# A change to a kernel

A Trainium2 kernel in raw Bass. Each change is traced through the code before it is run; then its result is given, and at the end why.

## The inputs

From the reference program:

~~~python
kernel_name = 'mk_lm_tower_d1_tok_ids512_r4_daef56'
~~~

The reference program's inputs, by name, type and shape:

~~~text
x: int32 [16, 256]
fside_BS_position: float32 [16, 256]
L0_tok_embeddings: float32 [3072, 128]
L0_tok_centers: float32 [3072]
L0_tok_log_variances: float32 [3072]
L0_attn_W_DQ: float32 [128, 64]
L0_attn_W_UQ: float32 [64, 256]
L0_attn_W_QR: float32 [64, 256]
L0_attn_W_DKV: float32 [128, 128]
L0_attn_W_UK: float32 [128, 64]
L0_attn_W_UV: float32 [128, 128]
L0_attn_W_KR: float32 [128, 64]
L0_attn_W_VR: float32 [128, 512]
L0_attn_W_O: float32 [512, 128]
L0_attn_q_ln_w: float32 [64]
L0_attn_kv_ln_w: float32 [128]
L0_attn_q_head_norm_w: float32 [64]
L0_attn_k_head_norm_w: float32 [64]
L0_ffn_w1: float32 [64, 128, 256]
L0_ffn_b1: float32 [64, 256]
L0_ffn_w2: float32 [64, 256, 128]
L0_ffn_b2: float32 [64, 128]
L0_ffn_router_w: float32 [128, 64]
L0_ffn_router_b: float32 [64]
~~~

## The kernel

This version passes the check below. Parts that the changes do not touch are left out, as marked.

~~~python
from contextlib import ExitStack
import numpy as np
import concourse.bass as bass
from concourse import mybir
F32 = mybir.dt.float32
F32R = mybir.dt.float32r
I32 = mybir.dt.int32
ACT = mybir.ActivationFunctionType
ALU = mybir.AluOpType
AX = mybir.AxisListType
P = 128
BATCH, SEQ, DIM = 16, 256, 128
TOKENS = BATCH * SEQ
TILES = TOKENS // P
CENTERS = 3072
CHUNKS = CENTERS // P
TOPK = 10
CHR_JUMP = 2.0
HEADS, KV, HD, DN, DR = 8, 2, 64, 32, 32
GROUP = HEADS // KV
LQ, LKV = 64, 128
EXPERTS, HIDDEN, ACTIVE = 64, 256, 42
DROPPED = EXPERTS - ACTIVE
RMS_EPS = 1e-6
LN_EPS = 1e-5
# ... lines 26 to 34 stand in the diff
def after(eng, sem, value):
    if not isinstance(value, int) or value > 0:
        eng.wait_ge(sem, value)
def hold(eng, sem, value):
    eng.wait_ge(sem, value)
    if not isinstance(value, int):
        eng.nop(nofuse=True)
def chained(eng, sem, done):
    count = [done]
    def link(instruction):
        instruction.then_inc(sem, 1)
        count[0] = count[0] + 1
        hold(eng, sem, count[0])
    return link
def in_pairs(eng, step, n, body=2):
    for t in range(body):
        step(t, t)
# ... lines 52 to 100 stand in the diff
        def sem(name):
            return ctx.enter_context(nc.semaphore(name))
        tok_rows = sb("tok_rows", [TILES, P], I32)
# ... lines 104 to 181 stand in the diff
            dve.tensor_copy(tok_f[:], tok_rows[:]).then_inc(posf, 1)
            dve.wait_ge(posf, 1)
            dve.scalar_tensor_tensor(out=abs_rows[:], in0=tok_f[:], scalar=CHR_JUMP, in1=pos_rows[:],
# ... lines 185 to 242 stand in the diff
        chosen = sem("chosen")
        turned = sem("turned")
# ... lines 245 to 324 stand in the diff
                    pe.wait_ge(copied, t * PARTS + (k + 1))
                    for c in range(PC):
# ... lines 327 to 339 stand in the diff
        x_t = sb("x_t", [P, 2, P])
        junk = sb("junk", [P, LQ + LKV])
        ps_x = ctx.enter_context(nc.psum_tensor("ps_x", [P, 2, 512], F32))
        ps_c = ctx.enter_context(nc.psum_tensor("ps_c", [P, 2, 512], F32))
        var_eps = sem("var_eps")
        rooted = sem("p_rooted")
        rstd_ready = sem("rstd_ready")
        normed = sem("normed")
        turned = sem("p_turned")
        x_copied = sem("x_copied")
        projected = sem("projected")
        c_copied = sem("c_copied")
        squared = sem("p_squared")
        block = ctx.enter_context(nc.Block(name="project"))
        @block.scalar
        def _(act):
            act.wait_ge(var_eps, 1)
            act.activation(root[:], shifted[:], ACT.Sqrt).then_inc(rooted, 1)
            def latents(t, b):
                act.wait_ge(projected, t + 1)
                act.activation(c_raw[:, t, :], ps_c[:, b, 0:C_COLS], ACT.Copy).then_inc(c_copied, 1)
                act.wait_ge(c_copied, t + 1)
                after(act, squared, t)
                act.activation(junk[:, C_Q:C_KV], c_raw[:, t, C_Q:C_KV], ACT.Square, accum_out=ss[:, t, 0:1])
                act.activation(junk[:, C_KV:C_KR], c_raw[:, t, C_KV:C_KR], ACT.Square, accum_out=ss[:, t, 1:2]
                               ).then_inc(squared, 1)
            def step(t, b):
                act.wait_ge(turned, t + 1)
                act.activation(x_t[:, b, :], ps_x[:, b, 0:P], ACT.Copy).then_inc(x_copied, 1)
                if not isinstance(t, int) or t >= 1:
                    latents(t - 1, 1 - b)
            in_pairs(act, step, TILES)
            latents(TILES - 1, 1)
# ... lines 373 to 378 stand in the diff
            def add_residual(t):
                dve.wait_ge(c_copied, t + 1)
                dve.tensor_tensor(h[:, t, :], h[:, t, :], c_raw[:, t, C_RES:C_COLS], ALU.add)
            def step(t, b):
                after(dve, turned, t - 1)
                dve.tensor_scalar(xn[:, b, :], h[:, t, :], mv[:, t, 0:1], rstd[:, bass.ds(t, 1)], ALU.subtract,
                                  ALU.mult).then_inc(normed, 1)
                if not isinstance(t, int) or t >= 2:
                    add_residual(t - 2)
            in_pairs(dve, step, TILES)
            add_residual(TILES - 2)
# ... lines 390 to 399 stand in the diff
                after(pe, x_copied, t - 1)
                pe.transpose(ps_x[:, b, 0:P], xn[:, b, :], ident[:]).then_inc(turned, 1)
                if not isinstance(t, int) or t >= 1:
                    product(t - 1, 1 - b)
            in_pairs(pe, step, TILES)
            product(TILES - 1, 1)
def heads(nc, ident, w_q, w_kv, cos2, sin2, c_raw, ss, qk, v_all, hs):
    with ExitStack() as ctx:
        def sb(name, shape, dt=F32):
            return ctx.enter_context(nc.sbuf_tensor(name, shape, dt))
        def sem(name):
            return ctx.enter_context(nc.semaphore(name))
        mean_sq = sb("mean_sq", [P, 2, TILES])
        root = sb("h_root", [P, 2, TILES])
        rms = sb("rms", [P, 2, TILES])
        cn = sb("cn", [P, 2, LQ + LKV])
        c_t = sb("c_t", [P, 2, 2 * P])
        turned_cos = sb("turned_cos", [P, NH, DR])
        turned_sin = sb("turned_sin", [P, NH, DR])
        sq = sb("sq", [P, NH, HD])
        ps_ct = ctx.enter_context(nc.psum_tensor("ps_ct", [P, 2, 512], F32))
        ps_q = ctx.enter_context(nc.psum_tensor("ps_q", [P, 2, 512], F32))
        ps_kv = ctx.enter_context(nc.psum_tensor("ps_kv", [P, 2, 512], F32))
# ... lines 423 to 426 left out
        turned = sem("c_turned")
# ... lines 428 to 431 left out
        block = ctx.enter_context(nc.Block(name="heads"))
        half = DR // 2
        @block.scalar
        def _(act):
            act.wait_ge(mean_ready, 2)
            act.activation(root[:], mean_sq[:], ACT.Sqrt).then_inc(rooted, 1)
            def copy_out(t, b):
                act.wait_ge(projected, t + 1)
                act.activation(qk[:, t, 0:HEADS, :], ps_q[:, b, :].rearrange("p (n d) -> p n d", d=HD), ACT.Copy)
                act.activation(qk[:, t, HEADS:NH, 0:DN], ps_kv[:, b, 0:KV * DN].rearrange("p (n d) -> p n d", d=DN),
                               ACT.Copy)
                act.activation(v_all[:, t, :], ps_kv[:, b, KV * DN:KV * (DN + HD)], ACT.Copy)
                act.activation(qk[:, t, HEADS:NH, DN:HD], c_raw[:, t, C_KR:C_RES].rearrange("p (n d) -> p n d", d=DR),
                               ACT.Copy).then_inc(out_copied, 1)
            def step(t, b):
                act.wait_ge(turned, t + 1)
                act.activation(c_t[0:LQ, b, 0:P], ps_ct[0:LQ, b, 0:P], ACT.Copy)
                act.activation(c_t[:, b, P:2 * P], ps_ct[:, b, P:2 * P], ACT.Copy).then_inc(c_copied, 1)
                if not isinstance(t, int) or t >= 1:
                    copy_out(t - 1, 1 - b)
# ... lines 452 to 454 left out
        def _(dve):
# ... lines 456 to 459 left out
            dve.reciprocal(rms[:], root[:]).then_inc(rms_ready, 1)
            dve.wait_ge(rms_ready, 1)
            def rope(t, b):
                dve.wait_ge(out_copied, t + 1)
                link = chained(dve, rope_step, t * 3)
                x = qk[:, t, :, DN:HD]
                cos = cos2[:, b:b + 1, :].broadcast_to([P, NH, DR])
                sin = sin2[:, b:b + 1, :].broadcast_to([P, NH, DR])
# ... lines 468 to 474 left out
            def step(t, b):
                after(dve, turned, t - 1)
                dve.tensor_scalar(cn[:, b, 0:LQ], c_raw[:, t, C_Q:C_KV], rms[:, 0, bass.ds(t, 1)], None, ALU.mult)
                dve.tensor_scalar(cn[:, b, LQ:], c_raw[:, t, C_KV:C_KR], rms[:, 1, bass.ds(t, 1)], None, ALU.mult
                                  ).then_inc(normed, 1)
                if not isinstance(t, int) or t >= 2:
                    rope(t - 2, b)
# ... lines 482 to 485 left out
        def _(pe):
            def product(t, b):
# ... lines 488 to 493 left out
            def step(t, b):
                pe.wait_ge(normed, t + 1)
                if not isinstance(t, int) or t >= 2:
                    hold(pe, c_copied, t - 1)
                pe.transpose(ps_ct[0:LQ, b, 0:P], cn[:, b, 0:LQ], ident[:])
                pe.transpose(ps_ct[:, b, P:2 * P], cn[:, b, LQ:], ident[:]).then_inc(turned, 1)
                if not isinstance(t, int) or t >= 1:
                    product(t - 1, 1 - b)
            in_pairs(pe, step, TILES)
            product(TILES - 1, 1)
def attend(nc, h, ident, causal, w_out, k_scale, qk, v_all, hs, mv):
    UNITS = 2 * BATCH
    with ExitStack() as ctx:
        def sb(name, shape, dt=F32):
            return ctx.enter_context(nc.sbuf_tensor(name, shape, dt))
        def sem(name):
            return ctx.enter_context(nc.semaphore(name))
# ... lines 511 to 524 left out
        ps_s = ctx.enter_context(nc.psum_tensor("ps_s", [P, HEADS, SEQ], F32))
        ps_p = ctx.enter_context(nc.psum_tensor("ps_p", [P, HEADS, P], F32))
        ps_qy = ctx.enter_context(nc.psum_tensor("ps_qy", [P, GROUP, P], F32))
        ps_ko = ctx.enter_context(nc.psum_tensor("ps_ko", [P, GROUP, P], F32))
# ... lines 529 to 547 left out
        block = ctx.enter_context(nc.Block(name="attend"))
# ... lines 549 to 552 left out
        def _(act):
# ... lines 554 to 561 left out
            def copy_o(u):
                act.wait_ge(mixed, u + 1)
                act.activation(o_t[:], ps_ko[:], ACT.Copy).then_inc(o_copied, 1)
            def exps(u, r):
                keys = (r % 2 + 1) * P
                act.wait_ge(max_ready, u + 1)
                for n in range(HEADS):
                    last = act.activation(sm[:, r, n, 0:keys], sm[:, r, n, 0:keys], ACT.Exp,
                                          bias=neg_max[:, r, n:n + 1], accum_out=rowsum[:, r, n:n + 1])
                last.then_inc(exp_done, 1)
            def step(u, r):
                copy_qk(u, r)
                if not isinstance(u, int) or u >= 2:
                    copy_o(u - 2)
                exps(u, r)
# ... lines 577 to 580 left out
        def _(pool):
            pool.wait_ge(rms_ready, 1)
            def norm_qk(u, r):
# ... lines 584 to 588 left out
                pool.tensor_copy(v_s[:, s, q, :], v_all[:, u, :]).then_inc(qk_normed, 1)
# ... lines 590 to 595 left out
            def step(u, r):
                norm_qk(u, r)
                if not isinstance(u, int) or u >= 1:
                    norm_weights(u - 1, (r - 1) % 4)
# ... lines 600 to 602 left out
        def _(dve):
            dve.tensor_scalar(mean_sq[:], hs[:], 1.0 / HD, RMS_EPS, ALU.mult, ALU.add).then_inc(mean_ready, 1)
            dve.wait_ge(rooted, 1)
            dve.reciprocal(rms[:], mean_sq[:]).then_inc(rms_ready, 1)
# ... lines 607 to 609 left out
            def invert(u, r):
                dve.wait_ge(exp_done, u + 1)
                dve.reciprocal(rinv[:, r, :], rowsum[:, r, :]).then_inc(rinv_ready, 1)
            def mask(u, r):
# ... lines 614 to 617 left out
                dve.tensor_tensor(sm[:, r, :, q * P:(q + 1) * P], ps_s[:, :, q * P:(q + 1) * P],
                                  causal[:].unsqueeze(1).broadcast_to([P, HEADS, P]), ALU.add).then_inc(masked, 1)
# ... lines 620 to 622 left out
            def add_y(u):
                link = chained(dve, mv_step, u * 2)
# ... lines 625 to 630 left out
            def step(u, r):
                old = not isinstance(u, int) or u >= 2
                if old:
                    first = blocks_before(u - 2, r)
# ... lines 635 to 650 left out
        def _(pe):
            def turn_p(u, r, count, k):
# ... lines 653 to 655 left out
                for n in range(HEADS):
                    last = pe.transpose(ps_p[:, n, :], sm[:, r, n, k * P:(k + 1) * P], ident[:])
                last.then_inc(p_turned, 1)
# ... lines 659 to 668 left out
            def mix(u, r, count):
                q, s = r % 2, r // 2 % 2
                pe.wait_ge(p_copied, count + q + 1)
                for g in range(KV):
                    for k in range(q + 1):
                        last = pe.matmul(ps_ko[g * HD:(g + 1) * HD, :, :], v_s[:, s, k, g * HD:(g + 1) * HD],
                                         p_t[:, k, g * GROUP:(g + 1) * GROUP, :], start=(k == 0), stop=(k == q))
                last.then_inc(mixed, 1)
            def score(u, r):
# ... lines 678 to 680 left out
                for j in range(GROUP):
                    for g in range(KV):
                        at = slice(g * HD, (g + 1) * HD)
                        last = pe.matmul(ps_s[:, g * GROUP + j, 0:(q + 1) * P], q_t[at, j, :],
                                         k_t[at, s, 0:(q + 1) * P], start=True, stop=True)
                last.then_inc(scored, 1)
            def project_out(u):
                pe.wait_ge(o_copied, u + 1)
                for j in range(GROUP):
                    last = pe.matmul(ps_qy[:, 0, :], o_t[:, j, :], w_out[:, j, :], start=(j == 0),
                                     stop=(j == GROUP - 1))
                last.then_inc(y_ready, 1)
            def step(u, r):
                old = not isinstance(u, int) or u >= 2
                if old:
                    first = blocks_before(u - 2, r)
# ... lines 697 to 714 left out
def route(nc, h, ident, ones_row, router_rev, router_b_rev, mv, rstd, x_hi, x_lo, comb_t):
    with ExitStack() as ctx:
        def sb(name, shape, dt=F32):
            return ctx.enter_context(nc.sbuf_tensor(name, shape, dt))
        def sem(name):
            return ctx.enter_context(nc.semaphore(name))
# ... lines 721 to 732 left out
        left = sb("left", [P, EXPERTS])
# ... lines 734 to 742 left out
        ps_c = ctx.enter_context(nc.psum_tensor("r_ps_c", [P, 2, 512], F32))
        loads = sem("r_loads")
# ... lines 745 to 748 left out
        turned = sem("r_turned")
# ... lines 750 to 761 left out
        block = ctx.enter_context(nc.Block(name="route"))
        def cols(t):
            return bass.ds(t * P, P)
        @block.sync
        def _(sp):
            sp.dma_start(rw[:], router_rev).then_inc(loads, 16)
            sp.dma_start(rb[:], router_b_rev.rearrange("(a n) -> a n", a=1)).then_inc(loads, 16)
        @block.scalar
        def _(act):
# ... lines 771 to 777 left out
            def first_exp(t, b):
                act.wait_ge(max_ready, t + 1)
                act.activation(e1[:, b, :], ps_l[:, b, 0:EXPERTS], ACT.Exp, bias=neg_max[:, b, :],
                               accum_out=s1[:, b, :]).then_inc(exp_one, 1)
# ... lines 782 to 788 left out
            def step(t, b):
                copy_x(t, b)
                if not isinstance(t, int) or t >= 2:
                    copy_pair(t - 2, b)
                first_exp(t, b)
                second_exp(t, b)
# ... lines 795 to 798 left out
        def _(pool):
            def step(t, b):
                pool.wait_ge(hi_ready, t + 1)
                pool.tensor_tensor(x_lo[:, cols(t)], x_s[:, b, :], x_hi[:, cols(t)].bitcast(F32), ALU.subtract
                                   ).then_inc(x_used, 1)
            in_pairs(pool, step, TILES)
        @block.vector
        def _(dve):
# ... lines 807 to 819 left out
            def choose(t, b):
                link = chained(dve, top_step, t * STEPS)
# ... lines 822 to 843 left out
            STEPS = 1 + 2 * 3 + 1 + 3
            norm(0, 0)
            def step(t, b):
                probabilities(t, b)
                choose(t, b)
# ... lines 849 to 870 left out
            def step(t, r):
                b = r % 2
                pe.wait_ge(normed, t + 1)
                after(pe, hi_ready, t - 1)
                pe.transpose(ps_x[:, b, 0:P], xn[:, b, :], ident[:]).then_inc(turned, 1)
                logit(t, b)
                if not isinstance(t, int) or t >= 2:
                    turn_pair(t - 2, b)
# ... lines 879 to 881 left out
def experts(nc, h, ident, pair_ident, x_hi, x_lo, comb_t, w1, b1, w2, b2_rev, out):
    LAG = 4
    STEPS = 2 * EXPERTS
    RING = LAG
# ... lines 886 to 889 left out
        def sb(name, shape, dt=F32):
            return ctx.enter_context(nc.sbuf_tensor(name, shape, dt))
        def sem(name):
            return ctx.enter_context(nc.semaphore(name))
# ... lines 894 to 908 left out
        ps_h = ctx.enter_context(nc.psum_tensor("f_ps_h", [P, 2, HC, GT], F32))
        ps_c = ctx.enter_context(nc.psum_tensor("f_ps_c", [P, 2, GT], F32))
# ... lines 911 to 927 left out
        block = ctx.enter_context(nc.Block(name="experts"))
# ... lines 929 to 934 left out
            def load(in_sweep, r):
                sp.dma_start(w_raw[:, r, 0, :], w1[in_sweep]).then_inc(w_in[r], 16)
                sp.dma_start(w_raw[:, r, 1, :].rearrange("p (c n) -> p c n", c=HC),
                             w2[in_sweep].rearrange("(c p) n -> p c n", p=P)).then_inc(w_in[r], 16)
# ... lines 939 to 1102 left out
    half = DR // 2
    inv_freq = 1.0 / 500000.0 ** (np.arange(0, DR, 2, dtype=np.float32) / DR)
    freqs = np.outer(np.arange(SEQ, dtype=np.float32), inv_freq)
    cos, sin = np.cos(freqs).astype(np.float32), np.sin(freqs).astype(np.float32)
# ... lines 1107 to 1134 left out
~~~

## The check

Each version is built for the chip and then run in the instruction-level simulator with its race detector on. The run must end, and the outputs must be finite and agree with the reference within bounds. A version can fail by a data race, a semaphore race, a deadlock, NaN or inf, wrong values, a read of memory that it has not written, or a refusal by the build. The simulator fills memory that was never written with NaN and refuses most reads of bytes that still belong to an earlier tile.

## Change 1, to the kernel above

~~~diff
--- before.py
+++ after.py
@@ -26,9 +26,13 @@
 MARK = -3.0e38
 MASKED = -1.0e30
 GT = 512
-SWEEP_TOKENS = 2 * GT
+GROUPS = 2
+SWEEP_TOKENS = GROUPS * GT
 SWEEPS = TOKENS // SWEEP_TOKENS
 WRING = 4
+PARTS = 2
+CLASSES = 4
+LOADS_OF_ATTENTION = 7 + 6 * KV + 4
 C_Q, C_KV, C_KR, C_COLS = 0, LQ, LQ + LKV, LQ + LKV + KV * DR + DIM
 C_RES = C_COLS - DIM
 NH = HEADS + KV
@@ -52,49 +56,110 @@
     with eng.Fori(1, n // body) as i:
         for b in range(body):
             step(i * body + b, b)
+def in_range(t, n):
+    return not isinstance(t, int) or 0 <= t < n
 def lm_tower(nc, tok, pos, emb, centers, logvar, w_dq, w_uq, w_qr, w_dkv, w_uk, w_uv, w_kr, w_vr, w_o,
              q_ln, kv_ln, q_hn, k_hn, w1, b1, w2, b2_rev, router_rev, router_b_rev, rope_cos, rope_sin, out):
+    comb_rows = nc.dram_tensor("comb_rows", [EXPERTS, TOKENS], F32, kind="Internal").ap()
     with ExitStack() as whole:
         def keep(name, shape, dt=F32):
             return whole.enter_context(nc.sbuf_tensor(name, shape, dt))
         h = keep("h", [P, TILES, DIM])
         ident = keep("ident", [P, P])
+        ones_row = keep("ones_row", [1, P])
         pair_ident = keep("pair_ident", [P, EXPERTS])
-        ones_row = keep("ones_row", [1, P])
-        causal = keep("causal", [P, P])
-        npos = keep("npos", [P, TILES])
-        w_latent = keep("w_latent", [P, LQ + LKV + KV * DR + DIM])
-        w_q = keep("w_q", [LQ, GROUP, KV, HD])
-        w_kv = keep("w_kv", [P, KV * DN + KV * HD])
-        w_out = keep("w_out", [P, GROUP, DIM])
-        k_scale = keep("k_scale", [P, 1])
-        cos2 = keep("cos2", [P, SEQ // P, DR])
-        sin2 = keep("sin2", [P, SEQ // P, DR])
         mv = keep("mv", [P, TILES, 2])
         rstd = keep("rstd", [P, TILES])
-        setup(nc, tok, pos, w_dq, w_uq, w_qr, w_dkv, w_uk, w_uv, w_kr, w_vr, w_o, q_ln, kv_ln, q_hn, k_hn,
-              rope_cos, rope_sin, ident, pair_ident, ones_row, causal, npos, w_latent, w_q, w_kv, w_out, k_scale,
-              cos2, sin2)
-        embed(nc, emb, centers, logvar, h, ident, npos, mv)
-        with ExitStack() as mid:
-            qk = mid.enter_context(nc.sbuf_tensor("qk", [P, TILES, HEADS + KV, HD], F32))
-            v_all = mid.enter_context(nc.sbuf_tensor("v_all", [P, TILES, KV * HD], F32))
-            ss = mid.enter_context(nc.sbuf_tensor("ss", [P, TILES, 2], F32))
-            hs = mid.enter_context(nc.sbuf_tensor("hs", [P, TILES, HEADS + KV], F32))
-            with ExitStack() as first:
-                c_raw = first.enter_context(nc.sbuf_tensor("c_raw", [P, TILES, C_COLS], F32))
-                project(nc, h, ident, w_latent, mv, rstd, c_raw, ss)
-                heads(nc, ident, w_q, w_kv, cos2, sin2, c_raw, ss, qk, v_all, hs)
-            attend(nc, h, ident, causal, w_out, k_scale, qk, v_all, hs, mv)
+        with ExitStack() as attention:
+            def part(name, shape, dt=F32):
+                return attention.enter_context(nc.sbuf_tensor(name, shape, dt))
+            w = {
+                "latent": part("w_latent", [P, C_COLS]),
+                "q": part("w_q", [LQ, GROUP, KV, HD]),
+                "kv": part("w_kv", [P, KV * DN + KV * HD]),
+                "out": part("w_out", [P, GROUP, DIM]),
+                "q_in": part("wq_in", [LQ, GROUP, KV, HD]),
+                "kv_in": part("wkv_in", [P, KV * DN + KV * HD]),
+                "vr_in": part("vr_in", [P, GROUP, KV, HD]),
+                "qln": part("qln", [LQ, 1]),
+                "kvln": part("kvln", [P, 1]),
+                "hn": part("hn", [P, 2]),
+                "k_scale": part("k_scale", [P, 1]),
+                "cos": part("cos2", [P, SEQ // P, DR]),
+                "sin": part("sin2", [P, SEQ // P, DR]),
+            }
+            causal = part("causal", [P, P])
+            w_loaded = attention.enter_context(nc.semaphore("w_loaded"))
+            with ExitStack() as tower:
+                flag = tower.enter_context(nc.sbuf_tensor("flag", [1, 1], I32))
+                e = embed_buffers(nc, tower)
+                npos = tower.enter_context(nc.sbuf_tensor("npos", [P, TILES], F32))
+                def load_weights(sp):
+                    return load_attention(sp, w, w_loaded, w_dq, w_uq, w_qr, w_dkv, w_uk, w_uv, w_kr, w_vr, w_o,
+                                          q_ln, kv_ln, q_hn, k_hn, rope_cos, rope_sin)
+                setup(nc, tok, pos, centers, logvar, emb, e, ident, pair_ident, ones_row, causal, npos)
+                embed(nc, e, h, ident, npos, mv, flag, False, load_weights)
+                embed(nc, e, h, ident, npos, mv, flag, True, None)
+            with ExitStack() as mid:
+                qk = mid.enter_context(nc.sbuf_tensor("qk", [P, TILES, NH, HD], F32))
+                v_all = mid.enter_context(nc.sbuf_tensor("v_all", [P, TILES, KV * HD], F32))
+                ss = mid.enter_context(nc.sbuf_tensor("ss", [P, TILES, 2], F32))
+                hs = mid.enter_context(nc.sbuf_tensor("hs", [P, TILES, NH], F32))
+                with ExitStack() as first:
+                    c_raw = first.enter_context(nc.sbuf_tensor("c_raw", [P, TILES, C_COLS], F32))
+                    project(nc, h, ident, w, w_loaded, mv, rstd, c_raw, ss)
+                    heads(nc, ident, w["q"], w["kv"], w["cos"], w["sin"], c_raw, ss, qk, v_all, hs)
+                attend(nc, h, ident, causal, w["out"], w["k_scale"], qk, v_all, hs, mv)
         with ExitStack() as last:
             x_hi = last.enter_context(nc.sbuf_tensor("x_hi", [P, TOKENS], F32R))
             x_lo = last.enter_context(nc.sbuf_tensor("x_lo", [P, TOKENS], F32R))
             comb_t = last.enter_context(nc.sbuf_tensor("comb_t", [P, TOKENS], F32R))
+            rows_out = last.enter_context(nc.semaphore("rows_out"))
             route(nc, h, ident, ones_row, router_rev, router_b_rev, mv, rstd, x_hi, x_lo, comb_t)
             experts(nc, h, ident, pair_ident, x_hi, x_lo, comb_t, w1, b1, w2, b2_rev, out)
-def setup(nc, tok, pos, w_dq, w_uq, w_qr, w_dkv, w_uk, w_uv, w_kr, w_vr, w_o, q_ln, kv_ln, q_hn, k_hn,
-          rope_cos, rope_sin, ident, pair_ident, ones_row, causal, npos, w_latent, w_q, w_kv, w_out, k_scale,
-          cos2, sin2):
+def load_attention(sp, w, loaded, w_dq, w_uq, w_qr, w_dkv, w_uk, w_uv, w_kr, w_vr, w_o, q_ln, kv_ln, q_hn, k_hn,
+                   rope_cos, rope_sin):
+    def load(to, source):
+        sp.dma_start(to, source).then_inc(loaded, 16)
+        issued.append(to)
+    issued = []
+    half = DR // 2
+    load(w["latent"][:, C_Q:C_KV], w_dq)
+    load(w["latent"][:, C_KV:C_KR], w_dkv)
+    load(w["latent"][:, C_KR:C_RES], w_kr)
+    load(w["kv_in"][:, 0:KV * DN], w_uk)
+    load(w["kv_in"][:, KV * DN:], w_uv)
+    load(w["qln"][:], q_ln.rearrange("(p a) -> p a", a=1))
+    load(w["kvln"][:], kv_ln.rearrange("(p a) -> p a", a=1))
+    for g in range(KV):
+        heads_of = slice(g * GROUP, (g + 1) * GROUP)
+        cols = slice(heads_of.start * DN, heads_of.stop * DN)
+        wide = slice(heads_of.start * HD, heads_of.stop * HD)
+        rows = slice(g * HD, (g + 1) * HD)
+        load(w["vr_in"][:, :, g, :], w_vr[:, wide].rearrange("k (j d) -> k j d", d=HD))
+        load(w["out"][rows, :, :], w_o[wide, :].rearrange("(j d) n -> d j n", d=HD))
+        load(w["q_in"][:, :, g, 0:DN], w_uq[:, cols].rearrange("k (j n) -> k j n", n=DN))
+        load(w["q_in"][:, :, g, DN:HD], w_qr[:, cols].rearrange("k (j n) -> k j n", n=DR))
+        load(w["hn"][rows, 0:1], q_hn.rearrange("(p a) -> p a", a=1))
+        load(w["hn"][rows, 1:2], k_hn.rearrange("(p a) -> p a", a=1))
+    for c in range(2):
+        at = slice(c * half, (c + 1) * half)
+        load(w["cos"][:, :, at], rope_cos.rearrange("(t p) d -> p t d", p=P))
+        load(w["sin"][:, :, at], rope_sin[c].rearrange("(t p) d -> p t d", p=P))
+    assert len(issued) == LOADS_OF_ATTENTION
+def embed_buffers(nc, ctx):
+    def sb(name, shape):
+        return ctx.enter_context(nc.sbuf_tensor(name, shape, F32))
+    return {
+        "cent": sb("cent", [P, CENTERS]),
+        "neg_prec": sb("neg_prec", [P, CENTERS]),
+        "table": sb("table", [P, CHUNKS, DIM]),
+        "z": sb("z", [P, 4, CENTERS]),
+        "gauss": sb("gauss", [P, 4, CENTERS]),
+        "gauss_t": sb("gauss_t", [P, PARTS, CHUNKS // PARTS, P]),
+        "loads": ctx.enter_context(nc.semaphore("e_loads")),
+    }
+def setup(nc, tok, pos, centers, logvar, emb, e, ident, pair_ident, ones_row, causal, npos):
     with ExitStack() as ctx:
         def sb(name, shape, dt=F32):
             return ctx.enter_context(nc.sbuf_tensor(name, shape, dt))
@@ -104,78 +169,38 @@
         pos_rows = sb("pos_rows", [TILES, P])
         tok_f = sb("tok_f", [TILES, P])
         abs_rows = sb("abs_rows", [TILES, P])
-        wq_in = sb("wq_in", [LQ, GROUP, KV, HD])
-        wkv_in = sb("wkv_in", [P, KV * DN + KV * HD])
-        vr_in = sb("vr_in", [P, GROUP, KV, HD])
-        vr_t = sb("vr_t", [P, GROUP, DIM])
-        qln = sb("qln", [LQ, 1])
-        kvln = sb("kvln", [P, 1])
-        hn = sb("hn", [P, 2])
         ps_pos = ctx.enter_context(nc.psum_tensor("ps_pos", [P, 512], F32))
-        ps_vr = ctx.enter_context(nc.psum_tensor("ps_vr", [P, GROUP, P], F32))
-        ps_m = ctx.enter_context(nc.psum_tensor("ps_m", [P, 512], F32))
-        loads = sem("loads")
         rows_in = sem("rows_in")
-        out_in = sem("out_in")
         zeroed = sem("zeroed")
         masks = sem("masks")
         posf = sem("posf")
         abs_ready = sem("abs_ready")
         pos_t = sem("pos_t")
-        vr_turned = sem("vr_turned")
-        vr_copied = sem("vr_copied")
-        m_ready = sem("m_ready")
         block = ctx.enter_context(nc.Block(name="setup"))
         @block.sync
         def _(sp):
             sp.dma_start(tok_rows[:], tok.rearrange("b (t p) -> (b t) p", p=P)).then_inc(rows_in, 16)
             sp.dma_start(pos_rows[:], pos.rearrange("b (t p) -> (b t) p", p=P)).then_inc(rows_in, 16)
-            for g in range(KV):
-                sp.dma_start(vr_in[:, :, g, :], w_vr[:, g * GROUP * HD:(g + 1) * GROUP * HD]
-                             .rearrange("k (j d) -> k j d", d=HD)).then_inc(out_in, 16)
-            for g in range(KV):
-                sp.dma_start(w_out[g * HD:(g + 1) * HD, :, :],
-                             w_o[g * GROUP * HD:(g + 1) * GROUP * HD, :].rearrange("(j d) n -> d j n", d=HD)
-                             ).then_inc(out_in, 16)
-            sp.dma_start(w_latent[:, 0:LQ], w_dq).then_inc(loads, 16)
-            sp.dma_start(w_latent[:, LQ:LQ + LKV], w_dkv).then_inc(loads, 16)
-            sp.dma_start(w_latent[:, LQ + LKV:LQ + LKV + KV * DR], w_kr).then_inc(loads, 16)
-            for g in range(KV):
-                cols = slice(g * GROUP * DN, (g + 1) * GROUP * DN)
-                sp.dma_start(wq_in[:, :, g, 0:DN], w_uq[:, cols].rearrange("k (j n) -> k j n", n=DN)
-                             ).then_inc(loads, 16)
-                sp.dma_start(wq_in[:, :, g, DN:HD], w_qr[:, cols].rearrange("k (j n) -> k j n", n=DR)
-                             ).then_inc(loads, 16)
-            sp.dma_start(wkv_in[:, 0:KV * DN], w_uk).then_inc(loads, 16)
-            sp.dma_start(wkv_in[:, KV * DN:], w_uv).then_inc(loads, 16)
-            sp.dma_start(qln[:], q_ln.rearrange("(p a) -> p a", a=1)).then_inc(loads, 16)
-            sp.dma_start(kvln[:], kv_ln.rearrange("(p a) -> p a", a=1)).then_inc(loads, 16)
-            for g in range(KV):
-                sp.dma_start(hn[g * HD:(g + 1) * HD, 0:1], q_hn.rearrange("(p a) -> p a", a=1)).then_inc(loads, 16)
-                sp.dma_start(hn[g * HD:(g + 1) * HD, 1:2], k_hn.rearrange("(p a) -> p a", a=1)).then_inc(loads, 16)
-            half = DR // 2
-            for c in range(2):
-                sp.dma_start(cos2[:, :, c * half:(c + 1) * half],
-                             rope_cos.rearrange("(t p) d -> p t d", p=P)).then_inc(loads, 16)
-                sp.dma_start(sin2[:, :, c * half:(c + 1) * half],
-                             rope_sin[c].rearrange("(t p) d -> p t d", p=P)).then_inc(loads, 16)
-        n_loads = 3 + 2 * KV + 2 + 2 + 2 * KV + 4
+            for to, row in ((e["cent"], centers), (e["neg_prec"], logvar)):
+                sp.dma_start(to[:], row.rearrange("(a n) -> a n", a=1).broadcast_to([P, CENTERS])
+                             ).then_inc(e["loads"], 16)
+            sp.dma_start(e["table"][:], emb.rearrange("(c p) d -> p c d", p=P)).then_inc(e["loads"], 16)
         @block.gpsimd
         def _(pool):
             pool.memset(ident[:], 0.0).then_inc(zeroed, 1)
-            pool.memset(pair_ident[:], 0.0).then_inc(zeroed, 1)
             pool.memset(causal[:], 0.0).then_inc(zeroed, 1)
             pool.memset(ones_row[:], 1.0).then_inc(zeroed, 1)
+            pool.memset(pair_ident[:], 0.0).then_inc(zeroed, 1)
             pool.wait_ge(zeroed, 4)
             pool.affine_select(out=ident[:], in_=ident[:], compare_op=ALU.not_equal, fill=1.0, base=0,
-                               pattern=[[-1, P]], channel_multiplier=1).then_inc(masks, 1)
-            pool.affine_select(out=causal[:], in_=causal[:], compare_op=ALU.is_ge, fill=MASKED, base=0,
                                pattern=[[-1, P]], channel_multiplier=1).then_inc(masks, 1)
             pool.affine_select(out=pair_ident[:], in_=pair_ident[:], compare_op=ALU.not_equal, fill=1.0, base=0,
                                pattern=[[-1, EXPERTS]], channel_multiplier=1).then_inc(masks, 1)
             pool.wait_ge(masks, 3)
             pool.affine_select(out=pair_ident[:], in_=pair_ident[:], compare_op=ALU.not_equal, fill=1.0,
                                base=-EXPERTS, pattern=[[-1, EXPERTS]], channel_multiplier=1).then_inc(masks, 1)
+            pool.affine_select(out=causal[:], in_=causal[:], compare_op=ALU.is_ge, fill=MASKED, base=0,
+                               pattern=[[-1, P]], channel_multiplier=1).then_inc(masks, 1)
         @block.vector
         def _(dve):
             dve.wait_ge(rows_in, 32)
@@ -185,58 +210,39 @@
                                      op0=ALU.mult, op1=ALU.add).then_inc(abs_ready, 1)
             dve.wait_ge(pos_t, 1)
             dve.tensor_scalar(npos[:], ps_pos[:, 0:TILES], -1.0, None, ALU.mult)
-            dve.wait_ge(loads, 16 * n_loads)
-            dve.tensor_scalar(w_q[:], wq_in[:], qln[:, 0:1], None, ALU.mult)
-            dve.tensor_scalar(w_kv[:], wkv_in[:], kvln[:, 0:1], None, ALU.mult)
-            dve.scalar_tensor_tensor(out=k_scale[:], in0=hn[:, 0:1], scalar=float(HD) ** -0.5, in1=hn[:, 1:2],
-                                     op0=ALU.mult, op1=ALU.mult)
-            dve.wait_ge(vr_turned, 1)
-            dve.tensor_copy(vr_t[:], ps_vr[:]).then_inc(vr_copied, 1)
-            dve.wait_ge(m_ready, 1)
-            dve.tensor_copy(w_latent[:, LQ + LKV + KV * DR:], ps_m[:, 0:DIM])
         @block.tensor
         def _(pe):
-            pe.wait_ge(masks, 4)
+            pe.wait_ge(masks, 2)
             pe.wait_ge(abs_ready, 1)
             pe.transpose(ps_pos[:, 0:TILES], abs_rows[:], ident[0:TILES, 0:TILES]).then_inc(pos_t, 1)
-            pe.wait_ge(out_in, 16 * 2 * KV)
-            for j in range(GROUP):
-                last = pe.transpose(ps_vr[:, j, :], vr_in[:, j].rearrange("k g d -> k (g d)"), ident[:])
-            last.then_inc(vr_turned, 1)
-            pe.wait_ge(vr_copied, 1)
-            for j in range(GROUP):
-                last = pe.matmul(ps_m[:, 0:DIM], vr_t[:, j, :], w_out[:, j, :], start=(j == 0), stop=(j == GROUP - 1))
-            last.then_inc(m_ready, 1)
-def embed(nc, emb, centers, logvar, h, ident, npos, mv):
-    PARTS = 2
+def embed(nc, e, h, ident, npos, mv, flag, general, load_weights):
+    RING = 4
     PC = CHUNKS // PARTS
+    kind = "g_" if general else "e_"
+    cent, neg_prec, table, z, gauss, gauss_t = (e[k] for k in ("cent", "neg_prec", "table", "z", "gauss", "gauss_t"))
     with ExitStack() as ctx:
         def sb(name, shape, dt=F32):
-            return ctx.enter_context(nc.sbuf_tensor(name, shape, dt))
+            return ctx.enter_context(nc.sbuf_tensor(kind + name, shape, dt))
         def sem(name):
-            return ctx.enter_context(nc.semaphore(name))
-        cent = sb("cent", [P, CENTERS])
-        neg_prec = sb("neg_prec", [P, CENTERS])
-        table = sb("table", [P, CHUNKS, DIM])
-        z = sb("z", [P, 2, CENTERS])
-        marked = sb("marked", [P, CENTERS])
-        gauss = sb("gauss", [P, 2, CENTERS])
-        gauss_t = sb("gauss_t", [P, PARTS, PC, P])
+            return ctx.enter_context(nc.semaphore(kind + name))
+        found = sb("found", [P, CLASSES, 8])
+        left = sb("left", [P, CLASSES, 8])
+        eighth = sb("eighth", [P, 1])
+        doubt = sb("doubt", [P, TILES])
+        doubts = sb("doubts", [P, 1])
+        ones_col = sb("ones_col", [P, 1])
         top_a = sb("top_a", [P, 8])
         top_b = sb("top_b", [P, 8])
-        wsum = sb("wsum", [P, 2])
-        rsum = sb("rsum", [P, 2])
+        wsum = sb("wsum", [P, RING])
+        rsum = sb("rsum", [P, RING])
         stats = sb("stats", [P, 6])
         mvt = sb("mvt", [P, 2])
-        ps_t = [ctx.enter_context(nc.psum_tensor(f"ps_t{k}", [P, PC, P], F32)) for k in range(PARTS)]
-        ps_h = ctx.enter_context(nc.psum_tensor("ps_h", [P, 2, 512], F32))
-        loads = sem("e_loads")
-        table_in = sem("table_in")
+        ps_t = [ctx.enter_context(nc.psum_tensor(f"{kind}ps_t{k}", [P, PC, P], F32)) for k in range(PARTS)]
+        ps_h = ctx.enter_context(nc.psum_tensor(kind + "ps_h", [P, 2, 512], F32))
         prec_exp = sem("prec_exp")
         prec = sem("prec")
         squared = sem("squared")
         z_ready = sem("z_ready")
-        z_read = sem("z_read")
         gauss_ready = sem("gauss_ready")
         sel_step = sem("sel_step")
         fin_step = sem("fin_step")
@@ -245,80 +251,128 @@
         copied = sem("copied")
         product = sem("product")
         tile_done = sem("tile_done")
-        block = ctx.enter_context(nc.Block(name="embed"))
-        @block.sync
-        def _(sp):
-            sp.dma_start(cent[:], centers.rearrange("(a n) -> a n", a=1).broadcast_to([P, CENTERS])).then_inc(loads, 16)
-            sp.dma_start(neg_prec[:], logvar.rearrange("(a n) -> a n", a=1).broadcast_to([P, CENTERS])
-                         ).then_inc(loads, 16)
-            sp.dma_start(table[:], emb.rearrange("(c p) d -> p c d", p=P)).then_inc(table_in, 16)
+        flag_step = sem("flag_step")
+        flag_summed = sem("flag_summed")
+        block = ctx.enter_context(nc.Block(name=kind + "embed"))
+        def engine_program(eng, body):
+            if not general:
+                body(eng)
+                return
+            with eng.If(eng.value_load(flag[0:1, 0:1], min_val=0, max_val=P) > 0):
+                body(eng)
+        if load_weights is not None:
+            @block.sync
+            def _(sp):
+                load_weights(sp)
         @block.scalar
         def _(act):
-            act.wait_ge(loads, 32)
-            act.activation(neg_prec[:], neg_prec[:], ACT.Exp, scale=-1.0).then_inc(prec_exp, 1)
+            def square(t, r):
+                if in_range(t, TILES):
+                    after(act, chosen, t - (RING - 1))
+                    act.activation(z[:, r, :], cent[:], ACT.Square, bias=npos[:, bass.ds(t, 1)]).then_inc(squared, 1)
+            def exponential(t, r):
+                if in_range(t, TILES):
+                    act.wait_ge(z_ready, t + 1)
+                    act.activation(gauss[:, r, :], z[:, r, :], ACT.Exp).then_inc(gauss_ready, 1)
             def copy_out(t):
-                for k in range(PARTS):
-                    act.wait_ge(turned, t * PARTS + (k + 1))
-                    after(act, product, t)
-                    act.activation(gauss_t[:, k], ps_t[k][:], ACT.Copy).then_inc(copied, 1)
-            def step(t, b):
-                after(act, z_read, t - 1)
-                act.activation(z[:, b % 2, :], cent[:], ACT.Square, bias=npos[:, bass.ds(t, 1)]).then_inc(squared, 1)
-                if not isinstance(t, int) or t >= 2:
-                    copy_out(t - 2)
-                act.wait_ge(z_ready, t + 1)
-                act.activation(gauss[:, b % 2, :], z[:, b % 2, :], ACT.Exp).then_inc(gauss_ready, 1)
-            in_pairs(act, step, TILES)
-            copy_out(TILES - 2)
-            copy_out(TILES - 1)
+                if in_range(t, TILES):
+                    for k in range(PARTS):
+                        act.wait_ge(turned, t * PARTS + (k + 1))
+                        after(act, product, t)
+                        act.activation(gauss_t[:, k], ps_t[k][:], ACT.Copy).then_inc(copied, 1)
+            def step(t, r):
+                square(t, r)
+                exponential(t - 1, (r - 1) % RING)
+                copy_out(t - 3)
+            def body(act):
+                if not general:
+                    act.wait_ge(e["loads"], 48)
+                    act.activation(neg_prec[:], neg_prec[:], ACT.Exp, scale=-1.0).then_inc(prec_exp, 1)
+                in_pairs(act, step, TILES, RING)
+                for t in range(TILES, TILES + 3):
+                    step(t, t % RING)
+            engine_program(act, body)
         @block.gpsimd
         def _(pool):
-            pool.wait_ge(prec, 1)
-            def step(t, b):
+            def step(t, r):
                 pool.wait_ge(squared, t + 1)
-                pool.tensor_tensor(z[:, b % 2, :], z[:, b % 2, :], neg_prec[:], ALU.mult).then_inc(z_ready, 1)
-            in_pairs(pool, step, TILES)
+                pool.tensor_tensor(z[:, r, :], z[:, r, :], neg_prec[:], ALU.mult).then_inc(z_ready, 1)
+            def body(pool):
+                if not general:
+                    pool.wait_ge(prec, 1)
+                in_pairs(pool, step, TILES, RING)
+            engine_program(pool, body)
         @block.vector
         def _(dve):
-            dve.wait_ge(prec_exp, 1)
-            dve.tensor_scalar(neg_prec[:], neg_prec[:], -0.5, None, ALU.mult).then_inc(prec, 1)
-            def select(t, b):
+            def quick_select(t, r):
+                link = chained(dve, sel_step, t * 6)
+                hold(dve, z_ready, t + 1)
+                if r or not isinstance(t, int):
+                    hold(dve, chosen, t)
+                of_class = z[:, r, :].rearrange("p (n c) -> p c n", c=CLASSES)
+                for c in range(CLASSES - 1):
+                    dve.max(found[:, c, :], of_class[:, c, :])
+                link(dve.max(found[:, CLASSES - 1, :], of_class[:, CLASSES - 1, :]))
+                link(dve.max(top_a[:], found[:]))
+                link(dve.match_replace(left[:], top_a[:], found[:], MARK))
+                link(dve.max(top_b[:], left[:]))
+                link(dve.tensor_reduce(eighth[:], found[:, :, 7], AX.X, ALU.max))
+                link(dve.tensor_scalar(doubt[:, bass.ds(t, 1)], eighth[:], top_b[:, TOPK - 8:TOPK - 7],
+                                       top_b[:, TOPK - 9:TOPK - 8], ALU.max, ALU.is_ge))
+                dve.wait_ge(gauss_ready, t + 1)
+                dve.scalar_tensor_tensor(out=gauss[:, r, :], in0=z[:, r, :], scalar=top_b[:, TOPK - 9:TOPK - 8],
+                                         in1=gauss[:, r, :], op0=ALU.is_ge, op1=ALU.mult,
+                                         accum_out=wsum[:, r:r + 1]).then_inc(chosen, 1)
+            def general_select(t, r):
                 link = chained(dve, sel_step, t * 5)
                 hold(dve, gauss_ready, t + 1)
-                link(dve.max(top_a[:], z[:, b, :]))
-                dve.match_replace(marked[:], top_a[:], z[:, b, :], MARK).then_inc(z_read, 1)
-                hold(dve, z_read, t + 1)
-                link(dve.max(top_b[:], marked[:]))
+                link(dve.max(top_a[:], z[:, r, :]))
+                link(dve.match_replace(z[:, r, :], top_a[:], z[:, r, :], MARK))
+                link(dve.max(top_b[:], z[:, r, :]))
                 link(dve.memset(top_b[:, TOPK - 8:8], MARK))
-                link(dve.match_replace(marked[:], top_b[:], marked[:], MARK))
-                dve.scalar_tensor_tensor(out=gauss[:, b, :], in0=marked[:], scalar=MARK, in1=gauss[:, b, :],
-                                         op0=ALU.is_le, op1=ALU.mult, accum_out=wsum[:, b:b + 1]
+                link(dve.match_replace(z[:, r, :], top_b[:], z[:, r, :], MARK))
+                dve.scalar_tensor_tensor(out=gauss[:, r, :], in0=z[:, r, :], scalar=MARK, in1=gauss[:, r, :],
+                                         op0=ALU.is_le, op1=ALU.mult, accum_out=wsum[:, r:r + 1]
                                          ).then_inc(chosen, 1)
+                hold(dve, chosen, t + 1)
+            def finish(t, r):
+                if not in_range(t, TILES):
+                    return
+                link = chained(dve, fin_step, t * 4)
                 dve.wait_ge(chosen, t + 1)
-                link(dve.reciprocal(rsum[:, b:b + 1], wsum[:, b:b + 1]))
-            def finish(t, b):
-                link = chained(dve, fin_step, t * 3)
+                link(dve.reciprocal(rsum[:, r:r + 1], wsum[:, r:r + 1]))
                 dve.wait_ge(product, t + 1)
-                link(dve.tensor_scalar(h[:, t, :], ps_h[:, b, 0:DIM], rsum[:, b:b + 1], None, ALU.mult))
+                link(dve.tensor_scalar(h[:, t, :], ps_h[:, r % 2, 0:DIM], rsum[:, r:r + 1], None, ALU.mult))
                 link(dve.bn_stats(stats[:], h[:, t, :]))
                 link(dve.bn_aggr(mvt[:], stats[:]))
                 dve.tensor_copy(mv[:, t, :], mvt[:]).then_inc(tile_done, 1)
-            def step(t, b):
-                select(t, b)
-                if not isinstance(t, int) or t >= 1:
-                    finish(t - 1, 1 - b)
-            in_pairs(dve, step, TILES)
-            finish(TILES - 1, (TILES - 1) % 2)
+                hold(dve, tile_done, t + 1)
+            def step(t, r):
+                (general_select if general else quick_select)(t, r)
+                finish(t - 2, (r - 2) % RING)
+            def body(dve):
+                if not general:
+                    dve.memset(ones_col[:], 1.0).then_inc(flag_step, 1)
+                    dve.wait_ge(prec_exp, 1)
+                    dve.tensor_scalar(neg_prec[:], neg_prec[:], -0.5, None, ALU.mult).then_inc(prec, 1)
+                in_pairs(dve, step, TILES, RING)
+                for t in (TILES - 2, TILES - 1):
+                    finish(t, t % RING)
+                if not general:
+                    dve.tensor_reduce(doubts[:], doubt[:], AX.X, ALU.max).then_inc(flag_step, 1)
+                    dve.wait_ge(flag_summed, 1)
+                    dve.tensor_copy(flag[:], ps_h[0:1, 0, 0:1])
+            engine_program(dve, body)
         @block.tensor
         def _(pe):
-            pe.wait_ge(table_in, 16)
-            def step(t, b):
+            def step(t, r):
+                b = r % 2
                 pe.wait_ge(chosen, t + 1)
                 for k in range(PARTS):
                     after(pe, copied, (t - 1) * PARTS + (k + 1))
                     for c in range(PC):
                         at = (k * PC + c) * P
-                        last = pe.transpose(ps_t[k][:, c, :], gauss[:, b, at:at + P], ident[:])
+                        last = pe.transpose(ps_t[k][:, c, :], gauss[:, r, at:at + P], ident[:])
                     last.then_inc(turned, 1)
                 after(pe, tile_done, t - 1)
                 for k in range(PARTS):
@@ -327,13 +381,27 @@
                         last = pe.matmul(ps_h[:, b, 0:DIM], gauss_t[:, k, c, :], table[:, k * PC + c, :],
                                          start=(k == 0 and c == 0), stop=(k == PARTS - 1 and c == PC - 1))
                 last.then_inc(product, 1)
-            in_pairs(pe, step, TILES)
-def project(nc, h, ident, w_latent, mv, rstd, c_raw, ss):
+            def body(pe):
+                in_pairs(pe, step, TILES, RING)
+                if not general:
+                    pe.wait_ge(flag_step, 2)
+                    pe.wait_ge(tile_done, TILES)
+                    pe.matmul(ps_h[0:1, 0, 0:1], doubts[:], ones_col[:], start=True, stop=True
+                              ).then_inc(flag_summed, 1)
+            engine_program(pe, body)
+def project(nc, h, ident, w, w_loaded, mv, rstd, c_raw, ss):
     with ExitStack() as ctx:
         def sb(name, shape, dt=F32):
             return ctx.enter_context(nc.sbuf_tensor(name, shape, dt))
         def sem(name):
             return ctx.enter_context(nc.semaphore(name))
+        vr_t = sb("vr_t", [P, GROUP, DIM])
+        ps_vr = ctx.enter_context(nc.psum_tensor("ps_vr", [P, GROUP, P], F32))
+        ps_m = ctx.enter_context(nc.psum_tensor("ps_m", [P, 512], F32))
+        vr_turned = sem("vr_turned")
+        vr_copied = sem("vr_copied")
+        m_ready = sem("m_ready")
+        w_ready = sem("w_ready")
         shifted = sb("p_shifted", [P, TILES])
         root = sb("p_root", [P, TILES])
         xn = sb("xn", [P, 2, DIM])
@@ -373,6 +441,15 @@
         @block.vector
         def _(dve):
             dve.tensor_scalar(shifted[:], mv[:, :, 1], LN_EPS, None, ALU.add).then_inc(var_eps, 1)
+            dve.wait_ge(w_loaded, 16 * LOADS_OF_ATTENTION)
+            dve.tensor_scalar(w["q"][:], w["q_in"][:], w["qln"][:, 0:1], None, ALU.mult)
+            dve.tensor_scalar(w["kv"][:], w["kv_in"][:], w["kvln"][:, 0:1], None, ALU.mult)
+            dve.scalar_tensor_tensor(out=w["k_scale"][:], in0=w["hn"][:, 0:1], scalar=float(HD) ** -0.5,
+                                     in1=w["hn"][:, 1:2], op0=ALU.mult, op1=ALU.mult)
+            dve.wait_ge(vr_turned, 1)
+            dve.tensor_copy(vr_t[:], ps_vr[:]).then_inc(vr_copied, 1)
+            dve.wait_ge(m_ready, 1)
+            dve.tensor_copy(w["latent"][:, C_RES:C_COLS], ps_m[:, 0:DIM]).then_inc(w_ready, 1)
             dve.wait_ge(rooted, 1)
             dve.reciprocal(rstd[:], root[:]).then_inc(rstd_ready, 1)
             dve.wait_ge(rstd_ready, 1)
@@ -390,10 +467,20 @@
             add_residual(TILES - 1)
         @block.tensor
         def _(pe):
+            pe.wait_ge(w_loaded, 16 * LOADS_OF_ATTENTION)
+            for j in range(GROUP):
+                last = pe.transpose(ps_vr[:, j, :], w["vr_in"][:, j].rearrange("k g d -> k (g d)"), ident[:])
+            last.then_inc(vr_turned, 1)
+            pe.wait_ge(vr_copied, 1)
+            for j in range(GROUP):
+                last = pe.matmul(ps_m[:, 0:DIM], vr_t[:, j, :], w["out"][:, j, :], start=(j == 0),
+                                 stop=(j == GROUP - 1))
+            last.then_inc(m_ready, 1)
+            pe.wait_ge(w_ready, 1)
             def product(t, b):
                 pe.wait_ge(x_copied, t + 1)
                 after(pe, c_copied, t - 1)
-                pe.matmul(ps_c[:, b, 0:C_COLS], x_t[:, b, :], w_latent[:], start=True, stop=True
+                pe.matmul(ps_c[:, b, 0:C_COLS], x_t[:, b, :], w["latent"][:], start=True, stop=True
                           ).then_inc(projected, 1)
             def step(t, b):
                 pe.wait_ge(normed, t + 1)
~~~

### Trace

1. The diff, hunk by hunk:
   - Constants: `GROUPS`, `PARTS = 2`, `CLASSES = 4`, `LOADS_OF_ATTENTION = 7 + 6 * KV + 4`; `in_range` is added.
   - `lm_tower`: buffers regrouped under `attention`, `tower`, `mid`; new dict `w`, `flag`, `w_loaded`, `comb_rows`, `rows_out`; `embed` is called twice.
   - `load_attention` and `embed_buffers` are new: 23 claimed DMAs on `w_loaded`, and `z`/`gauss` become rings of 4.
   - `setup`: weight loads and weight products leave; centre, logvar and table loads enter on `e["loads"]`; the Pool memsets and `affine_select`s are reordered; PE waits `masks` 2 instead of 4.
   - `embed`: ring of 4, `quick_select`, `general_select`, flag matmul, per-engine `If`.
   - `project`: the weight products (`vr_t`, `ps_vr`, `ps_m`, `w_ready`) move here.

2. Load counts. `load_attention` issues 3 latent + 2 `kv_in` + `qln` + `kvln` = 7, then 6 for each of 2 groups = 12, then 2 for each of 2 halves = 4. That is 23, equal to the constant, and the waits in `project` are for 368. `e["loads"]` gets three increments of 16, and ACT waits 48. The counts close.

3. Does PE read `table` before it lands, now that `pe.wait_ge(table_in, 16)` is gone? PE waits `chosen`, which follows `gauss_ready`, which follows ACT's `act.wait_ge(e["loads"], 48)`. The Trainium skill's DMA page says that only the full count means the data has landed, and 48 is the full total of three transfers. Closed by that chain.

4. Pool in `setup`, run by hand on the new text. Four memsets (`ident`, `causal`, `ones_row`, `pair_ident`) each raise `zeroed`, and `pool.wait_ge(zeroed, 4)` is met. The hunk removes two lines: the tail of the `ident` select and the head of the `causal` select. What remains is the `ident` select with `pattern=[[-1, P]]` and `.then_inc(masks, 1)`.
   - `ident` select: `masks` = 1.
   - First `pair_ident` select (`base=0`): `masks` = 2.
   - `pool.wait_ge(masks, 3)`, an unchanged context line.
   - Second `pair_ident` select (`base=-EXPERTS`): would make 3.
   - `causal` select, now last: would make 4.

5. Can anything else supply the third increment? In the printed `setup`, SP increments `rows_in` and `e["loads"]`; DVE increments `posf` and `abs_ready`; PE increments `pos_t`. None touches `masks`, which is a local semaphore created by `masks = sem("masks")`. In the passing version the `causal` select stood before the wait and gave the third count; it now stands behind the wait. Pool's queue is in order, so neither later select can issue. Pool therefore waits for a count that only its own later instructions could provide.

6. Could another engine's progress release it? PE's `pe.wait_ge(masks, 2)` is met by the first two selects, so PE transposes `abs_rows`, DVE writes `npos`, and SP issues its DMAs. These engines finish their part of the block. Pool remains at `masks` >= 3 with the value 2, on every schedule and without dependence on data.

7. The remaining places, briefly. The `z` ring: `square(t)` waits `chosen` >= t - 3. For t = 4, slot 0, it waits 1, which is tile 0's last DVE read. That same selection had waited `gauss_ready` 1, so ACT's own read is over too. For t = 31 it waits 28, which covers tile 27 in slot 3. Closed.

8. The `gauss` ring: `exponential(4)` runs in ACT step 5 and overwrites slot 0, last read by PE's transposes of tile 0. ACT's step 3 ran `copy_out(0)`, which waited `turned` 1 and 2. Closed by that earlier wait.

9. Cycle between DVE, ACT and PE in the quick loop. DVE step t runs `quick_select(t)`, which needs `exponential(t)` in ACT step t + 1; this precedes `copy_out(t - 2)` there. `finish(t - 2)` needs tile t - 2's product, which needs that `copy_out`. PE step t waits `tile_done` t - 1, supplied by `finish(t - 2)`, whose product PE issued in step t - 2. For t = 2: `finish(0)` waits `product` 1, from PE step 0. No cycle appears.

10. Chained counts. `quick_select` has six links (class max, `top_a`, `match_replace`, `top_b`, `eighth`, `doubt`) against `t * 6`; `general_select` has five against `t * 5`; `finish` has four against `t * 4`. All agree. `top_b[:, 1:2]` is the tenth value and `2:3` the eleventh; a doubt is raised when the eleventh or any class's eighth reaches the tenth. This covers ties and a class holding too many.

11. The flag: `flag_step` reaches 2 after `ones_col` and `doubts`; PE also waits `tile_done` 32, so the last read of `ps_h` is over before the 1x1 matmul overwrites it. DVE waits `flag_summed` 1 before copying to `flag`. Banks in `embed`: each `ps_t` takes 12 x 128 x 4 = 6 KiB, 3 banks, twice, plus 2 for `ps_h`, which makes exactly 8.

12. `project`: DVE raises `var_eps`, then waits `w_loaded`, `vr_turned`, `m_ready`; PE waits `w_loaded`, `vr_copied`, `w_ready`. Each is produced before its partner blocks. Banks are 1 + 1 + 2 + 2 = 6. The product reads `w["latent"]` only after `w_ready`.

13. Weighing: the rings, counts and moved weights trace cleanly. The Pool wait in `setup` needs three increments with only two ahead of it, and no other engine raises `masks`. It is met in the first block, before any `embed` work, and holds on every schedule. The forecast is a hang at `pool.wait_ge(masks, 3)`.

Verdict before the run: it deadlocks (chance of passing: 3 in 100).

### Result

The version deadlocked.

~~~text
DeadlockException: Deadlock detected!
simulate(): machine quiescent with 5 timeline(s) still parked — deadlock:
  Core 0: PL waits for an instruction of its own.
  The program has branches, so an instruction said to be still to come may never run.
  Core 0: PL is stuck at I-72 (RegisterMove, just before kernel.py:200): masks (Sem104) is 2 and must be >= 3. PL I-70 (TensorScalarAffineSelect, kernel.py:200) would add 1, but comes 1 instruction after this wait, on the same engine; 1 more instruction would add to it.
  Core 0: ACT is stuck at I-94 (EventSemaphore, just before kernel.py:290): barrier_Pool_Activation_PE_DVE_SP_release (Sem97) is 0 and must be >= 1. PL I-103 (EventSemaphore, just before kernel.py:299) would add 4, but comes 7 instructions after I-72, where PL is stuck; 7 more instructions would add to it.
  Core 0: SP is stuck at I-100 (EventSemaphore, just before kernel.py:123): barrier_Pool_Activation_PE_DVE_SP_release (Sem97) is 0 and must be >= 1. PL I-103 (EventSemaphore, just before kernel.py:299) would add 4, but comes 7 instructions after I-72, where PL is stuck; 7 more instructions would add to it.
  Core 0: PE is stuck at I-96 (EventSemaphore, just before kernel.py:375): barrier_Pool_Activation_PE_DVE_SP_release (Sem97) is 0 and must be >= 1. PL I-103 (EventSemaphore, just before kernel.py:299) would add 4, but comes 7 instructions after I-72, where PL is stuck; 7 more instructions would add to it.
  ... the rest is left out
~~~

## Trying a fix

Step 4 of the trace found this fault: PL is stuck at I-72, `masks` 2 against 3, and I-70, one instruction later, would add 1. Waiting for 2 counts both selects ahead and leaves the two later increments ordered behind that wait.

~~~diff
--- before.py
+++ after.py
@@ -197,5 +197,5 @@
             pool.affine_select(out=pair_ident[:], in_=pair_ident[:], compare_op=ALU.not_equal, fill=1.0, base=0,
                                pattern=[[-1, EXPERTS]], channel_multiplier=1).then_inc(masks, 1)
-            pool.wait_ge(masks, 3)
+            pool.wait_ge(masks, 2)
             pool.affine_select(out=pair_ident[:], in_=pair_ident[:], compare_op=ALU.not_equal, fill=1.0,
                                base=-EXPERTS, pattern=[[-1, EXPERTS]], channel_multiplier=1).then_inc(masks, 1)
~~~

The `ident` select and the first `pair_ident` select supply exactly 2, so Pool passes and the in-place second select finds its input finished. The increments to 3 and 4 come after that wait, so PE's wait for 2 stays unambiguous; the block's end covers `causal` and `pair_ident`. No space or total changes. The remaining risk is everything the hang hid: the two `embed` passes, the `If`, the flag and the weight work in `project`. Those traced cleanly, so a pass is likely. Chance of passing: 82 in 100.

The patched version passed the check.

The patched version passed, which confirms the cause and that the run gets past `setup`; it was not run on a chip. The patch cures the fault, gives up nothing of the change and adds no order: `causal` stays last, and PE still waits for 2. The forecast says of the parts behind the hang, "Those traced cleanly". That is too wide: step 1 only lists the `If`, and no step follows it.

## Why change 1 failed

A wait can be met only by increments that stand ahead of it in its own queue or come from another engine. The rule comes from the code and the message, and a skill page has GpSimdE's queue as strict FIFO. Before the change three selects, `ident`, `causal` and the first `pair_ident`, stood ahead of the wait. A chip would hang too (not run); the Trainium skill's page on debugging hangs lists unsatisfiable semaphore waits as a usual cause.

The trace in hindsight. Steps 4 to 6 decided it, and the order and counts that they give for the changed version hold in the code. One clause of step 5 is false: in the passing version `causal` stood second and gave the second count, and the first `pair_ident` select gave the third. The forecast does not depend on it, since moving `causal` leaves two increments either way. The failing run stopped in `setup`, so it never tested the rings, link counts, flag matmul or `project` waits of steps 7 to 12. The patched version leaves those lines unchanged and passes, which settles them for the simulator only, and only on the branches that its run took: the `general` pass runs only if `flag` is above 0. None of the deciding steps rested on left-out lines.

To carry over. When a change reorders instructions that increment a semaphore around a wait on the same engine, recount the increments still ahead of that wait and look for any other engine that could supply the rest.
